# A change to a kernel

A Trainium2 kernel in raw Bass. Each change is traced through the code before it is run; then its result is given, and at the end why.

## The inputs

From the reference program:

~~~python
kernel_name = 'mk_gnn_preln_d1_gnn_r8_2806d4'
_drawn_inputs = setup_inputs
def setup_inputs(seed: int=0):
    np.random.seed(seed)
    _w = jnp.asarray
    def _rec_inputs():
        import jax
        import jax.numpy as jnp
        _gk = jax.random.key(seed)
        x = -0.000202 + 1 * jax.random.normal(jax.random.fold_in(_gk, 1), (12500, 64), jnp.float32)
        src = jax.random.randint(jax.random.fold_in(_gk, 2), (400000,), 0, 12500, jnp.int32)
        dst = jax.random.randint(jax.random.fold_in(_gk, 3), (400000,), 0, 12500, jnp.int32)
        _o = jnp.argsort(dst, stable=True)
        src = src[_o]
        dst = dst[_o]
        return (x, src, dst)
    x, src, dst = _rec_inputs()
    def _L0_gnn_setup():
        import jax, jax.numpy as jnp
        import numpy as np
        N_NODES = 12500
        N_EDGES = 200000
        IN_CH = 64
        OUT_CH = 64
        key = jax.random.key(seed)
        k1, k2, k3, k4 = jax.random.split(key, 4)
        x = jax.random.normal(k1, (N_NODES, IN_CH), dtype=jnp.float32)
        edge_index = jax.random.randint(k2, (2, N_EDGES), 0, N_NODES, dtype=jnp.int64)
        W1 = jax.random.normal(k3, (2 * IN_CH, OUT_CH), dtype=jnp.float32) * (1.0 / np.sqrt(2 * IN_CH))
        b1 = jnp.zeros((OUT_CH,), dtype=jnp.float32)
        W2 = jax.random.normal(k4, (OUT_CH, OUT_CH), dtype=jnp.float32) * (1.0 / np.sqrt(OUT_CH))
        b2 = jnp.zeros((OUT_CH,), dtype=jnp.float32)
        return {'x': x, 'edge_index': edge_index, 'W1': W1, 'b1': b1, 'W2': W2, 'b2': b2}
    _L0_gnn_all = _L0_gnn_setup()
    _L0_gnn_in = {k: v for k, v in _L0_gnn_all.items() if k in ('W1', 'b1', 'W2', 'b2')}
    del _L0_gnn_all
    return {'x': x, 'src': src, 'dst': dst, 'L0_gnn_W1': _L0_gnn_in['W1'], 'L0_gnn_b1': _L0_gnn_in['b1'], 'L0_gnn_W2': _L0_gnn_in['W2'], 'L0_gnn_b2': _L0_gnn_in['b2']}
def setup_inputs(seed=0):
    import zlib
    import numpy as np
    out = dict(_drawn_inputs(seed))
    spreads = {'L0_gnn_b1': (0.0, 0.1), 'L0_gnn_b2': (0.0, 0.1)}
    factors = {}
    for name, (base, spread) in spreads.items():
        noise = np.random.default_rng([zlib.crc32(name.encode()), seed]).standard_normal(out[name].shape)
        drawn = base * np.exp(spread * noise) if base else spread * noise
        out[name] = jnp.asarray(drawn.astype(out[name].dtype))
    for name, factor in factors.items():
        out[name] = (out[name] * factor).astype(out[name].dtype)
    return out
~~~

## The kernel

This version passes the check below. Parts that the changes do not touch are left out, as marked.

~~~python
from contextlib import ExitStack
import concourse.bass as bass
from concourse import mybir
F32 = mybir.dt.float32
BF16 = mybir.dt.bfloat16
FP16 = mybir.dt.float16
I32 = mybir.dt.int32
ALU = mybir.AluOpType
ACT = mybir.ActivationFunctionType
AX_X = mybir.AxisListType.X
FLT_MAX = 3.4028234663852886e38
EPS = 1e-5
P = 128
def edge_conv(nc, x, src, dst, W1, b1, W2, b2, out):
    N, C = x.shape
    E = src.shape[0]
    TILES = E // P
    CHUNK = 12
    RING = 18
    CHUNKS = TILES // CHUNK
    TAIL = TILES - CHUNKS * CHUNK
    assert E == P * TILES and 0 < TAIL <= 8 and TAIL % 2 == 1
    W = CHUNK * C
    GROUP = 8
    GROUPS = (CHUNK + GROUP - 1) // GROUP
    NP = 125
    NJ = N // NP
    SPARE = 96
    SPRAY = 112
    assert NP * NJ == N
    PIECES, PJ = 5, NJ // 5
    BLOCK = 160
    SAMPLES = E // BLOCK
    SCOLS = SAMPLES // NP
    assert SCOLS * NP == SAMPLES
    BLK_RING = 28
    BATCH = 10
    SEARCHES = NJ + 1
    AE_RING = 2
    ZW = 2500
    ZEROS = TILES * C // ZW
    assert ZEROS * ZW == TILES * C
    ZQ = 4
    assert ZEROS % ZQ == 0
    OUT_OF_RANGE = float(1 << 22)
    OCTET = 8
    PAGES = -(-N // (OCTET * P))
    PARTS = 3
    QUARTER = 32
    assert N - (PAGES - 1) * OCTET * P <= OCTET * QUARTER and PARTS * QUARTER <= P
    KEYS_AHEAD, MATCH_AHEAD, PICK_AHEAD, CHOOSE_AHEAD = 5, 4, 3, 2
    FREE = 2
    PRESET_AT = 5
    PREFIX = 14
    FIRST_PICK = PICK_AHEAD
    def picks_in(c):
        return FIRST_PICK <= c < CHUNKS
    def pick_number(c):
        return c - FIRST_PICK
    def picks_below(c):
        return max(0, min(c, CHUNKS) - FIRST_PICK)
    def gathered_tiles(c):
        return (CHUNK - 1 if picks_in(c) else CHUNK) if c < CHUNKS else TAIL
    def gathered_count(c):
        return 16 * sum(gathered_tiles(d) for d in range(c % RING, c + 1, RING))
    BATCHED = 13
    BATCHES = -(-(CHUNKS + 1) // BATCHED)
    SRC_RING = 3
    SPLIT_AHEAD, FLAGS_AHEAD = KEYS_AHEAD + 2, 4
    MARKS = 2 * BATCHED
    assert CHUNKS % BATCHED == 0
    PAGES_FIRST = PAGES // 2 + 1
    with ExitStack() as ctx:
        def sb(name, shape, dt=F32):
            return ctx.enter_context(nc.sbuf_tensor(name, shape, dt))
        def psum(name, shape, dt=F32):
            return ctx.enter_context(nc.psum_tensor(name, shape, dt))
        def sem(name):
            return ctx.enter_context(nc.semaphore(name))
        a_table = nc.dram_tensor("a_table", [N, C], F32).ap()
        b_table = nc.dram_tensor("b_table", [N, C], F32).ap()
        a_edges = nc.dram_tensor("a_edges", [E, C], F32).ap()
        states = nc.dram_tensor("states", [E, C], F32).ap()
        rows = sb("rows", [P, RING, W])
        a_fill = sb("a_fill", [P, AE_RING, W])
        state = sb("state", [P, 2, W])
        zt = sb("zt", [P, GROUPS, 512])
        src_idx = sb("src_idx", [P, SRC_RING, BATCHED, CHUNK], I32)
        same = sb("same", [P, TILES])
        keep = sb("keep", [P, 2, 2, BATCHED * CHUNK])
        dst_all = sb("dst_all", [P, TILES + 1], I32)
        shared = sb("shared", [P, PAGES * PARTS * OCTET * C // 2])
        xs = shared[:, 0:NJ * C].rearrange("p (j c) -> p j c", c=C)
        table = shared[:, :].bitcast(BF16).rearrange("p (g t w) -> p g t w", t=PARTS, w=OCTET * C)
        zero_rows = rows[:, PREFIX:RING, :].rearrange("p s w -> p (s w)")[:, 0:ZW]
        page = a_fill[:, :, :].rearrange("p s w -> p (s w)")[:, 0:2 * OCTET * C].rearrange(
            "p (s w) -> p s w", s=2)
        a_rows = sb("a_rows", [P, NJ, C])
        squares = sb("squares", [P, PJ * C])
        ht = sb("ht", [P, 2, 256])
        blocks = sb("blocks", [P, BLK_RING, BLOCK], I32)
        junk_act = zt[:, :, :].rearrange("p g w -> p (g w)").bitcast(mybir.dt.int8)
        ident = sb("ident", [P, P])
        ones = sb("ones", [P, P])
        w1_raw = sb("w1_raw", [P, 2, C])
        w1_diag = sb("w1_diag", [P, 2, 2, C])
        w2_diag = sb("w2_diag", [P, 2, C])
# ... lines 108 to 158 left out
        ps_m = psum("ps_m", [P, GROUPS, 512])
# ... lines 160 to 168 left out
        zero_row_set = sem("zero_row_set")
# ... lines 170 to 175 left out
        fill_step = sem("fill_step")
        max_step = sem("max_step")
# ... lines 178 to 203 left out
        same_ready = sem("same_ready")
        src_loaded = [sem(f"src_loaded{s}") for s in range(SRC_RING)]
        gathered = [sem(f"gathered{s}") for s in range(RING)]
        a_loaded = [sem(f"a_loaded{s}") for s in range(AE_RING)]
        carry_set = sem("carry_set")
        keep_ready = sem("keep_ready")
        z_ready = sem("z_ready")
        z_turned = sem("z_turned")
        relu_done = sem("relu_done")
        messages = sem("messages")
        state_stored = [sem(f"state_stored{s}") for s in range(2)]
        last_turned = sem("last_turned")
        carry_ready = sem("carry_ready")
# ... lines 217 to 242 left out
        src_lanes = src.rearrange("(p t) -> p t", p=P)
        dst_lanes = dst.rearrange("(p t) -> p t", p=P)
        dst_blocks = dst.rearrange("(b k) -> b k", k=BLOCK)
        a_lanes = a_edges.rearrange("(p t) c -> p (t c)", p=P)
        state_lanes = states.rearrange("(p t) c -> p (t c)", p=P)
        ROW_PARTS = ((0, SPRAY), (SPRAY, NP))
        def at(index, column):
            return bass.IndirectOffsetOnAxis(ap=index[:, column:column + 1], axis=0)
        def pairs(tiles):
            return [(k, min(2, tiles - k)) for k in range(0, tiles, 2)]
        def groups(tiles):
            return [(g, min(GROUP, tiles - g * GROUP)) for g in range((tiles + GROUP - 1) // GROUP)]
        block = ctx.enter_context(nc.Block())
        @block.sync
        def _(sp):
            for a, b in ROW_PARTS:
                sp.dma_start(dst_rows[a:b, :], dst.rearrange("(p k) -> p k", p=NP)[a:b, :]).then_inc(samples_loaded, 16)
            for q in range(PIECES):
                for a, b in ROW_PARTS:
                    sp.dma_start(xs[a:b, q * PJ:(q + 1) * PJ, :],
                                 x_nodes[a:b, q * PJ:(q + 1) * PJ, :]).then_inc(x_loaded[q], 16)
            def load_src(q):
                tiles = min(BATCHED * CHUNK, TILES - q * BATCHED * CHUNK)
                sp.dma_start(src_idx[:, q % SRC_RING, :, :].rearrange("p k t -> p (k t)")[:, 0:tiles],
                             src_lanes[:, q * BATCHED * CHUNK:q * BATCHED * CHUNK + tiles]
                             ).then_inc(src_loaded[q % SRC_RING], 16)
            for q in range(SRC_RING):
                load_src(q)
            sp.dma_start(dst_all[:, 1:], dst_lanes).then_inc(dst_loaded, 16)
            sp.wait_ge(zero_row_set, 1)
            for z in range(ZEROS):
                if z >= ZQ:
                    sp.wait_ge(zeros_stored[z % ZQ], 16 * (z // ZQ))
                sp.dma_start(a_lanes[:, z * ZW:(z + 1) * ZW], zero_rows).then_inc(zeros_stored[z % ZQ], 16)
            for s in range(ZQ):
                sp.wait_ge(zeros_stored[s], 16 * ZEROS // ZQ)
            sp.wait_ge(a_scattered, 16 * NJ)
            sp.wait_ge(page_part, PAGES * PARTS)
            for c in range(CHUNKS + 1):
                if c % BATCHED == 1 and SRC_RING <= c // BATCHED + 2 < BATCHES:
                    q = c // BATCHED + 2
                    over = (q - SRC_RING) * BATCHED + BATCHED - 1
                    sp.wait_ge(gathered[over % RING], gathered_count(over))
                    sp.wait_ge(keys_split, q - SRC_RING + 1)
                    load_src(q)
                tiles = CHUNK if c < CHUNKS else TAIL
                if c >= 1:
                    sp.wait_ge(fill_step, (c - 1) * CHUNK + 1)
                sp.dma_start(a_fill[:, c % AE_RING, 0:tiles * C],
                             a_lanes[:, c * W:c * W + tiles * C]).then_inc(a_loaded[c % AE_RING], 16)
            sp.wait_ge(picked, picks_below(CHUNKS) + FREE)
            sp.wait_ge(head_stored, 16)
            for a, b in ROW_PARTS:
                sp.dma_start(xs[a:b, :, :], x_nodes[a:b, :, :]).then_inc(x_again, 16)
            for g in range(NJ // BATCH):
                sp.wait_ge(out_ready, g + 1)
                for a, b in ROW_PARTS:
                    sp.dma_start(out_nodes[a:b, g * BATCH:(g + 1) * BATCH, :],
                                 a_rows[a:b, g * BATCH:(g + 1) * BATCH, :]).then_inc(out_stored, 16)
            sp.wait_ge(out_stored, 32 * (NJ // BATCH))
        @block.gpsimd
        def _(pool):
            nc.gpsimd.iota(rank_i[:, :], pattern=[[1, P + 1]], base=0, channel_multiplier=0).then_inc(pool_ranks, 1)
            nc.gpsimd.iota(page_i[:, :], pattern=[[P, PAGES]], base=0, channel_multiplier=1).then_inc(pool_ranks, 1)
            nc.gpsimd.iota(nid_i[0:NP, :], pattern=[[1, SEARCHES]], base=0, channel_multiplier=NJ).then_inc(pool_const, 1)
            nc.gpsimd.memset(ones[:, :], 1.0).then_inc(pool_step, 1)
            nc.gpsimd.memset(ident[:, :], 0.0).then_inc(pool_step, 1)
            nc.gpsimd.iota(lane_i[:, 0:1], pattern=[[0, 1]], base=-1, channel_multiplier=TILES).then_inc(pool_const, 1)
# ... lines 311 to 323 left out
            def gather_chunk(c, done=None):
                q, j = divmod(c, BATCHED)
                if j == 0:
                    pool.wait_ge(src_loaded[q % SRC_RING], (q // SRC_RING + 1) * 16)
                for t in range(gathered_tiles(c)):
                    nc.gpsimd.indirect_dma_start(
                        out=rows[:, c % RING, t * C:(t + 1) * C], out_offset=None,
                        in_=b_table, in_offset=at(src_idx[:, q % SRC_RING, j, :], t)).then_inc(done or gathered[c % RING], 16)
            def search(a, b):
                for j in range(a, min(b, SEARCHES)):
                    if j >= BLK_RING:
                        pool.wait_ge(blk_used, j - BLK_RING + 1)
                    nc.gpsimd.indirect_dma_start(
                        out=blocks[:, j % BLK_RING, :], out_offset=None,
                        in_=dst_blocks, in_offset=at(blk_idx, j)).then_inc(blk_loaded[j % BLK_RING], 16)
# ... lines 339 to 346 left out
            def scatter_a(a, b):
                for j in range(a, b):
                    nc.gpsimd.indirect_dma_start(
                        out=a_edges, out_offset=at(first_idx, j), in_=a_rows[:, j, :], in_offset=None,
                        bounds_check=E - 1, oob_is_err=False).then_inc(a_scattered, 16)
# ... lines 352 to 380 left out
        def _(act):
# ... lines 382 to 384 left out
            def count_blocks(until):
                for j in range(counted[0], until):
                    act.wait_ge(blk_loaded[j % BLK_RING], 16 * (j // BLK_RING + 1))
                    if j >= 2:
                        act.wait_ge(blk_used, j - 1)
                    nc.scalar.activation(junk_act[0:NP, j % 2 * BLOCK:(j % 2 + 1) * BLOCK], blocks[0:NP, j % BLK_RING, :],
                                         ACT.Sign, scale=-1.0, bias=nid_half[0:NP, j:j + 1],
                                         accum_out=below[0:NP, j:j + 1]).then_inc(blk_used, 1)
                counted[0] = until
            def square(q):
                act.wait_ge(centred, q + 1)
                if q >= 1:
                    act.wait_ge(var_ready, q)
                nc.scalar.activation(squares[0:NP, :], xs[0:NP, q * PJ:(q + 1) * PJ, :].rearrange("p j c -> p (j c)"),
                                     ACT.Square).then_inc(squared, 1)
            def deviation(q):
                act.wait_ge(var_ready, q + 1)
                nc.scalar.activation(stat[0:NP, q, 3, :], stat[0:NP, q, 2, :], ACT.Sqrt, scale=1.0 / C,
                                     bias=eps[0:NP, :]).then_inc(sd_ready, 1)
# ... lines 404 to 427 left out
            def load_page(g):
                first_row = g * OCTET * P
                full = min(P, (N - first_row) // OCTET)
                part = b_table[first_row:first_row + full * OCTET, :].rearrange("(l e) c -> l (e c)", e=OCTET)
                rest = (N - first_row) % OCTET if full < P else 0
                for top in range(0, PARTS * QUARTER, QUARTER) if g == PAGES - 1 else (0,):
                    act.dma_start(page[top:top + full, g % 2, :], part).then_inc(page_loaded[g % 2], 16)
                    if rest:
                        act.dma_start(page[top + full:top + full + 1, g % 2, 0:rest * C],
                                      b_table[N - rest:N, :].rearrange("(o e) c -> o (e c)", o=1)
                                      ).then_inc(page_loaded[g % 2], 16)
# ... lines 439 to 450 left out
            act.wait_ge(lane_idx_ready, 1)
            nc.scalar.activation(junk_act[:, 0:TILES], dst_all[:, 1:], ACT.Sign, scale=-1.0, bias=lane[:, 0:1],
                                 accum_out=lane[:, 1:2]).then_inc(first_count, 1)
            def flags(q):
                tiles = min(BATCHED * CHUNK, TILES - q * BATCHED * CHUNK)
                now = same[:, q * BATCHED * CHUNK:q * BATCHED * CHUNK + tiles]
                nc.scalar.activation(keep[:, q % 2, 0, 0:tiles], now, ACT.Relu)
                nc.scalar.activation(keep[:, q % 2, 1, 0:tiles], now, ACT.Copy, scale=FLT_MAX).then_inc(keep_ready, 1)
            def spread_keys(c):
                n = pick_number(c)
                q, j = divmod(c, BATCHED)
                act.wait_ge(keys_split, q + 1)
                act.wait_ge(keys_turned, n - 1 + FREE)
                nc.scalar.activation(key_diag[:, n % 2, :], ident_h[:, :], ACT.Copy,
                                     scale=key_octet[:, q % 2, 0, j:j + 1]).then_inc(keys_spread, 1)
            def mask(c):
                n = pick_number(c)
                act.wait_ge(picked, n + 1 + FREE)
                act.wait_ge(octets_marked, c // BATCHED + 1)
                act.wait_ge(chosen, n + FREE)
                for o in range(OCTET):
                    last = nc.scalar.activation(masked[:, o, :], ps_g[:, n % 2, o * C:(o + 1) * C], ACT.Copy,
                                                scale=octet_is[:, c % MARKS, o:o + 1])
                last.then_inc(octet_masked, 1)
            def step(c, k, tiles=CHUNK):
                if (c + FLAGS_AHEAD) % BATCHED == 0 and c >= BATCHED - FLAGS_AHEAD:
                    flags((c + FLAGS_AHEAD) // BATCHED)
                if picks_in(c + KEYS_AHEAD):
                    spread_keys(c + KEYS_AHEAD)
                for g, n in groups(tiles):
                    act.wait_ge(z_turned, c * GROUPS + g + 1)
                    full = n // 2 * P
                    last = nc.scalar.activation(zt[:, g, 0:full], ps_t[:, g, 0:full], ACT.Relu)
                    if n % 2:
                        last = nc.scalar.activation(zt[0:C, g, full:full + P], ps_t[0:C, g, full:full + P], ACT.Relu)
                    last.then_inc(relu_done, 1)
                if picks_in(c + CHOOSE_AHEAD):
                    mask(c + CHOOSE_AHEAD)
                act.wait_ge(max_step, c * CHUNK + tiles + 1)
                act.dma_start(state_lanes[:, c * W:c * W + tiles * C], state[:, k % 2, 0:tiles * C]
                              ).then_inc(state_stored[k % 2], 16)
            for g in range(PAGES):
                page_loads = g // 2 + 1
                if g == PAGES - 1:
                    page_loads += PARTS * (1 + (N % OCTET > 0)) - 1
                act.wait_ge(page_loaded[g % 2], 16 * page_loads)
                for t in range(PARTS):
                    if t >= 1:
                        act.wait_ge(page_left, 1 + g * (PARTS - 1) + t)
                    nc.scalar.activation(table[:, g, t, :], page[:, g % 2, :], ACT.Copy).then_inc(page_part, 1)
                if g + 2 < PAGES:
                    act.wait_ge(page_part, (g + 1) * PARTS)
                    load_page(g + 2)
            act.wait_ge(page_part, PAGES * PARTS)
            for t in range(1, PARTS):
                quarter = slice(t * QUARTER, (t + 1) * QUARTER)
                nc.scalar.activation(table[quarter, PAGES - 1, 0, :], table[quarter, PAGES - 1, t, :],
                                     ACT.Copy).then_inc(table_ready, 1)
            act.wait_ge(same_ready, 1)
            flags(0)
            act.sem_inc(octet_masked, FREE)
            act.sem_inc(keys_spread, FREE)
            for c in range(-KEYS_AHEAD, 0):
                if picks_in(c + KEYS_AHEAD):
                    spread_keys(c + KEYS_AHEAD)
            for c in range(CHUNKS):
                step(c, c)
                if c == PRESET_AT:
                    act.wait_ge(a_scattered, 16 * NJ)
                    nc.scalar.activation(a_rows[0:NP, :, :], b2_rows[0:NP, :].rearrange("p (o c) -> p o c", o=1)
                                         .to_broadcast((NP, NJ, C)), ACT.Copy, scale=-1.0).then_inc(maxima_preset, 1)
            step(CHUNKS, CHUNKS, TAIL)
            act.wait_ge(state_stored[0], 16 * (CHUNKS // 2 + 1))
            act.wait_ge(state_stored[1], 16 * (CHUNKS // 2))
        @block.tensor
        def _(pe):
            pe.wait_ge(samples_marked, 1)
            for m in range(SCOLS):
                nc.tensor.matmul(ps_s[0:NP, 0:SEARCHES], above[0:NP, m, 0:NP], ones_b[0:NP, :], start=m == 0, stop=False)
                last = nc.tensor.matmul(ps_s[0:NP, 0:SEARCHES], inside[0:NP, m, 0:NP], column[0:NP, m, :],
                                        start=False, stop=m == SCOLS - 1)
            last.then_inc(samples_counted, 1)
            pe.wait_ge(pool_const, 3)
            def turn_h(g):
                if 4 * g % PJ == 0:
                    pe.wait_ge(centred, 4 * g // PJ + 1)
                if g >= 2:
                    pe.wait_ge(ht_ready, g - 1)
                for a in range(2):
                    last = nc.tensor.transpose(ps_t[:, g % 2, a * NP:(a + 1) * NP],
                                               xs[0:NP, 4 * g + 2 * a:4 * g + 2 * a + 2, :].rearrange("p j c -> p (j c)"),
                                               ident[0:NP, 0:NP])
                last.then_inc(ht_ps, 1)
            def products(g):
                pe.wait_ge(ht_ready, g + 1)
                if g >= 2:
                    pe.wait_ge(a_ready, g - 1)
                    pe.wait_ge(b_ready, g - 1)
                for a in range(2):
                    last = nc.tensor.matmul(ps_m[0:NP, g % 2, a * 2 * P:(a + 1) * 2 * P], ht[:, g % 2, a * NP:(a + 1) * NP],
                                            w1_diag[:, :, :, :].rearrange("p h w n -> p (h w n)"), start=True, stop=True)
                last.then_inc(ab_ps, 1)
# ... lines 553 to 567 left out
            def turn_keys(c):
                n = pick_number(c)
                pe.wait_ge(keys_spread, n + 1 + FREE)
                pe.wait_ge(keys_matched, n - 1 + FREE)
                nc.tensor.matmul(ps_k[n % 2], ones_h[:, :], key_diag[:, n % 2, :], start=True, stop=True).then_inc(keys_turned, 1)
            def pick(c, pages):
                n = pick_number(c)
                half = n % 2
                if pages[0] == 0:
                    pe.wait_ge(keys_matched, n + 1 + FREE)
                    pe.wait_ge(octet_masked, n - 1 + FREE)
                for g in pages:
                    for t in range(PARTS if g < PAGES - 1 else 1):
                        last = nc.tensor.matmul(ps_g[:, half, :], key_is[:, half, g, :], table[:, g, t, :],
                                                start=(g, t) == (0, 0), stop=g == PAGES - 1)
                if pages[-1] == PAGES - 1:
                    last.then_inc(picked, 1)
            def step(c, k, tiles=CHUNK):
                for g, n in groups(tiles):
                    pe.wait_ge(z_ready, c * GROUPS + g + 1)
                    for a, m in pairs(n):
                        t = g * GROUP + a
                        last = nc.tensor.transpose(ps_t[0:m * C, g, a * C:a * C + P],
                                                   rows[:, k % RING, t * C:(t + m) * C], ident[:, :])
                    last.then_inc(z_turned, 1)
                if picks_in(c + PICK_AHEAD):
                    pick(c + PICK_AHEAD, range(PAGES_FIRST))
                for g, n in groups(tiles):
                    pe.wait_ge(relu_done, c * GROUPS + g + 1)
                    for a, m in pairs(n):
                        last = nc.tensor.matmul(ps_m[:, g, a * C:(a + m) * C], zt[0:m * C, g, a * C:a * C + P],
                                                w2_pair[0:m * C, 0:m * C], start=True, stop=True)
                    last.then_inc(messages, 1)
                if picks_in(c + KEYS_AHEAD):
                    turn_keys(c + KEYS_AHEAD)
                if picks_in(c + PICK_AHEAD):
                    pick(c + PICK_AHEAD, range(PAGES_FIRST, PAGES))
            pe.sem_inc(picked, FREE)
            pe.sem_inc(keys_turned, FREE)
            pe.wait_ge(table_ready, PARTS - 1)
            pe.wait_ge(caps_ready, 1)
            for c in range(-KEYS_AHEAD, 0):
                if picks_in(c + KEYS_AHEAD):
                    turn_keys(c + KEYS_AHEAD)
            for c in range(CHUNKS):
                step(c, c)
            step(CHUNKS, CHUNKS, TAIL)
            pe.wait_ge(max_step, CHUNKS * CHUNK + TAIL + 1)
            nc.tensor.transpose(ps_s[0:C, P:2 * P], state[:, 0, (TAIL - 1) * C:TAIL * C], ident[:, :]).then_inc(last_turned, 1)
            pe.wait_ge(carry_ready, 1)
            nc.tensor.transpose(ps_s[:, 2 * P:2 * P + C], carry_cap[:, :], ident[0:C, 0:C]).then_inc(carry_turned, 1)
        @block.vector
        def _(dve):
            steps = [0]
            def link(instruction):
                steps[0] += 1
                instruction.then_inc(dve_step, 1)
                dve.wait_ge(dve_step, steps[0])
            nc.vector.memset(w2_diag[:, :, :], 0.0).then_inc(w2_cleared, 1)
            nc.vector.memset(zero_rows, 0.0).then_inc(zero_row_set, 1)
            nc.vector.memset(eps[:, :], EPS)
            nc.vector.memset(blk_idx[:, :], 0)
            nc.vector.memset(first_idx[:, :], int(OUT_OF_RANGE))
            nc.vector.memset(last_idx[:, :], int(OUT_OF_RANGE))
            nc.vector.memset(a_rows[SPARE:, :, :], 0.0)
            nc.vector.memset(page[:, :, :], 0.0).then_inc(page_left, 1)
# ... lines 634 to 642 left out
            def nodes(values, n):
                return values[0:NP, 0:n].rearrange("p (o n) -> p o n", o=1).to_broadcast((NP, SCOLS, n))
            def samples(k, n):
                return smp[0:NP, k, :].rearrange("p (m o) -> p m o", o=1).to_broadcast((NP, SCOLS, n))
# ... lines 647 to 654 left out
            dve.wait_ge(pool_const, 3)
            nc.vector.tensor_scalar(nid_half[0:NP, :], nid_i[0:NP, :], -0.5, None, ALU.add).then_inc(consts_set, 1)
            dve.wait_ge(samples_counted, 1)
            link(nc.vector.tensor_scalar(blk[0:NP, :], ps_s[0:NP, 0:SEARCHES], -1.0, 0.0, ALU.add, ALU.max))
            nc.vector.tensor_copy(blk_idx[0:NP, :], blk[0:NP, :]).then_inc(blk_ready, 1)
            def piece(q):
                return xs[0:NP, q * PJ:(q + 1) * PJ, :]
            def spread(values):
                return values.rearrange("p (j o) -> p j o", o=1).to_broadcast((NP, PJ, C))
            def centre(q):
                dve.wait_ge(x_loaded[q], 32)
                s = stat[0:NP, q, :, :]
                link(nc.vector.tensor_reduce(s[:, 0, :], piece(q), AX_X, ALU.add))
                link(nc.vector.tensor_scalar(s[:, 1, :], s[:, 0, :], 1.0 / C, None, ALU.mult))
                nc.vector.tensor_tensor(piece(q), piece(q), spread(s[:, 1, :]), ALU.subtract).then_inc(centred, 1)
            def variance(q):
                dve.wait_ge(squared, q + 1)
                nc.vector.tensor_reduce(stat[0:NP, q, 2, :], squares[0:NP, :].rearrange("p (j c) -> p j c", c=C),
                                        AX_X, ALU.add).then_inc(var_ready, 1)
# ... lines 674 to 714 left out
            nc.vector.scalar_tensor_tensor(first_idx[0:NP, :], empty[0:NP, :], OUT_OF_RANGE, first[0:NP, 0:NJ],
                                           ALU.mult, ALU.add).then_inc(scatter_ready, 1)
            link(nc.vector.tensor_scalar(tmp_n[0:NP, :], first[0:NP, 1:SEARCHES], -1.0, 0.0, ALU.add, ALU.max))
            nc.vector.scalar_tensor_tensor(last_idx[0:NP, :], empty[0:NP, :], OUT_OF_RANGE, tmp_n[0:NP, :],
# ... lines 719 to 721 left out
            link(nc.vector.tensor_copy(lane[:, 5:6], lane_i[:, 0:1]))
            nc.vector.tensor_tensor(lane_i[:, 1:2], lane[:, 4:5], lane[:, 5:6], ALU.add).then_inc(caps_ready, 1)
            nc.vector.tensor_copy(ident_h[:, :], ident[:, :])
            link(nc.vector.tensor_copy(page_keys[:, :], page_i[:, :]))
# ... lines 726 to 737 left out
            dve.sem_inc(chosen, FREE)
            def tiles_of(c):
                return CHUNK if c < CHUNKS else TAIL
            def flag(c, kind, t):
                q, j = divmod(c, BATCHED)
                return keep[:, q % 2, kind, j * CHUNK + t:j * CHUNK + t + 1]
            def fill_ready(c):
                dve.wait_ge(a_loaded[c % AE_RING], (c // AE_RING + 1) * 16)
                dve.wait_ge(keep_ready, c // BATCHED + 1)
            def fill(c, t):
                slot = c % AE_RING
                if t == 0:
                    before = a_fill[:, 1 - slot, W - C:W]
                else:
                    before = a_fill[:, slot, (t - 1) * C:t * C]
                if c * CHUNK + t > 0:
                    dve.wait_ge(fill_step, c * CHUNK + t)
                here = a_fill[:, slot, t * C:(t + 1) * C]
                nc.vector.scalar_tensor_tensor(here, before, flag(c, 0, t), here,
                                               ALU.mult, ALU.add).then_inc(fill_step, 1)
            def add(c):
                dve.wait_ge(fill_step, c * CHUNK + tiles_of(c))
                if c < CHUNKS:
                    dve.wait_ge(gathered[c % RING], gathered_count(c))
                    if picks_in(c):
                        dve.wait_ge(chosen, pick_number(c) + 1 + FREE)
                else:
                    dve.wait_ge(ends_gathered, 16 + 16 * TAIL)
                for g, n in groups(tiles_of(c)):
                    part = slice(g * GROUP * C, (g * GROUP + n) * C)
                    nc.vector.tensor_tensor(rows[:, c % RING, part], rows[:, c % RING, part],
                                            a_fill[:, c % AE_RING, part], ALU.add).then_inc(z_ready, 1)
            def maximum(c, t):
                half = c % 2
                g, r = divmod(t, GROUP)
                if r == 0:
                    dve.wait_ge(messages, c * GROUPS + g + 1)
                if t == 0:
                    before = state[:, 1 - half, W - C:W]
                else:
                    before = state[:, half, (t - 1) * C:t * C]
                dve.wait_ge(max_step, c * CHUNK + t + 1)
                nc.vector.scalar_tensor_tensor(state[:, half, t * C:(t + 1) * C], before,
                                               flag(c, 1, t), ps_m[:, g, r * C:(r + 1) * C],
                                               ALU.min, ALU.max).then_inc(max_step, 1)
            def split_keys(q):
                half = q % 2
                column = src_idx[:, q % SRC_RING, :, CHUNK - 1]
                dve.wait_ge(src_loaded[q % SRC_RING], (q // SRC_RING + 1) * 16)
                link(nc.vector.tensor_scalar(key_bits[:, 0, :], column, 3, None, ALU.logical_shift_right))
                link(nc.vector.tensor_scalar(key_bits[:, 1, :], column, OCTET - 1, None, ALU.bitwise_and))
                if q >= 2:
                    dve.wait_ge(keys_spread, picks_below((q - 1) * BATCHED) + FREE)
                nc.vector.tensor_copy(key_octet[:, half, :, :], key_bits[:, :, :]).then_inc(keys_split, 1)
                dve.wait_ge(keys_split, q + 1)
                if q >= 2:
                    dve.wait_ge(octet_masked, picks_below((q - 1) * BATCHED) + FREE)
                nc.vector.tensor_tensor(
                    octet_is[:, half * BATCHED:(half + 1) * BATCHED, :],
                    octets[:, :].rearrange("p (k o) -> p k o", k=1).to_broadcast((P, BATCHED, OCTET)),
                    key_octet[:, half, 1, :].rearrange("p (k o) -> p k o", o=1).to_broadcast((P, BATCHED, OCTET)),
                    ALU.is_equal).then_inc(octets_marked, 1)
            def match_keys(c):
                n = pick_number(c)
                half = n % 2
                dve.wait_ge(keys_turned, n + 1 + FREE)
                dve.wait_ge(picked, n - 1 + FREE)
                nc.vector.tensor_tensor(
                    key_is[:, half, :, :],
                    ps_k[half].rearrange("p (o e) -> p o e", o=1).to_broadcast((P, PAGES, P)),
                    page_keys[:, :].rearrange("p (g o) -> p g o", o=1).to_broadcast((P, PAGES, P)),
                    ALU.is_equal).then_inc(keys_matched, 1)
            def choose(c):
                dve.wait_ge(octet_masked, pick_number(c) + 1 + FREE)
                nc.vector.tensor_reduce(rows[:, c % RING, W - C:W], masked[:, :, :].rearrange("p o c -> p c o"),
                                        AX_X, ALU.add).then_inc(chosen, 1)
            split_keys(0)
            for c in range(MATCH_AHEAD):
                if picks_in(c):
                    match_keys(c)
            LEAD = 2
            def fill_all(c):
                fill_ready(c)
                for t in range(CHUNK):
                    fill(c, t)
            for s in range(ZQ):
                dve.wait_ge(zeros_stored[s], 16 * ZEROS // ZQ)
            nc.vector.memset(state[:, 1, W - C:W], -FLT_MAX).then_inc(carry_set, 1)
            dve.wait_ge(ends_gathered, 16)
            dve.wait_ge(carry_set, 1)
            fill_all(0)
            add(0)
            fill_all(1)
            for c in range(CHUNKS):
                add(c + 1)
                if (c + SPLIT_AHEAD) % BATCHED == 0 and c + SPLIT_AHEAD < CHUNKS:
                    split_keys((c + SPLIT_AHEAD) // BATCHED)
                if picks_in(c + MATCH_AHEAD):
                    match_keys(c + MATCH_AHEAD)
                filled = tiles_of(c + 2) if c + 2 <= CHUNKS else 0
                if filled:
                    fill_ready(c + 2)
                if c >= 2:
                    dve.wait_ge(state_stored[c % 2], c // 2 * 16)
                for t in range(CHUNK + LEAD):
                    if t == CHUNK - 2 and picks_in(c + CHOOSE_AHEAD):
                        choose(c + CHOOSE_AHEAD)
                    if t < filled:
                        fill(c + 2, t)
                    if t >= LEAD:
                        maximum(c, t - LEAD)
            dve.wait_ge(state_stored[0], CHUNKS // 2 * 16)
            for t in range(TAIL):
                maximum(CHUNKS, t)
            dve.wait_ge(last_turned, 1)
            nc.vector.memset(carry[:, 0:1], -FLT_MAX)
            link(nc.vector.tensor_tensor_scan(carry[:, 1:P], caps[:, 1, 0:P - 1], ps_s[0:C, P:2 * P - 1], -FLT_MAX,
                                              ALU.min, ALU.max))
            nc.vector.tensor_tensor(carry_cap[:, :], carry[:, :], caps[:, 0, :], ALU.min).then_inc(carry_ready, 1)
            dve.wait_ge(carry_turned, 1)
            dve.wait_ge(head_loaded, 16)
            nc.vector.tensor_tensor(head_new[:, :], head[:, :], ps_s[:, 2 * P:2 * P + C], ALU.max).then_inc(head_ready, 1)
            dve.wait_ge(x_again, 32)
            for g in range(NJ // BATCH):
                dve.wait_ge(maxima[g], 16 * BATCH)
                part = a_rows[0:NP, g * BATCH:(g + 1) * BATCH, :]
                link(nc.vector.tensor_tensor(part, part, b2_rows[0:NP, :].rearrange("p (o c) -> p o c", o=1)
                                             .to_broadcast((NP, BATCH, C)), ALU.add))
                nc.vector.tensor_tensor(part, part, xs[0:NP, g * BATCH:(g + 1) * BATCH, :], ALU.add).then_inc(out_ready, 1)
_INS = ["x", "src", "dst", "L0_gnn_W1", "L0_gnn_b1", "L0_gnn_W2", "L0_gnn_b2"]
def kernel(**inputs):
# ... lines 869 to 874 left out
    for name in _INS:
        a = _np.ascontiguousarray(inputs[name])
        arrays[f"in_{name}_dram"] = a
        args.append(nc.dram_tensor(f"in_{name}_dram", a.shape, _mybir.dt.from_np(a.dtype), kind="ExternalInput").ap())
    shape = arrays["in_x_dram"].shape
    args.append(nc.dram_tensor("out_dram", shape, _mybir.dt.float32, kind="ExternalOutput").ap())
# ... lines 881 to 884 left out
~~~

## The check

Each version is built for the chip and then run in the instruction-level simulator with its race detector on. The run must end, and the outputs must be finite and agree with the reference within bounds. A version can fail by a data race, a semaphore race, a deadlock, NaN or inf, wrong values, a read of memory that it has not written, or a refusal by the build. The simulator fills memory that was never written with NaN and refuses most reads of bytes that still belong to an earlier tile.

## Change 1, to the kernel above

~~~diff
--- before.py
+++ after.py
@@ -16,12 +16,13 @@
     E = src.shape[0]
     TILES = E // P
     CHUNK = 12
-    RING = 18
+    RING = 17
     CHUNKS = TILES // CHUNK
     TAIL = TILES - CHUNKS * CHUNK
     assert E == P * TILES and 0 < TAIL <= 8 and TAIL % 2 == 1
     W = CHUNK * C
-    GROUP = 8
+    WORK_RING = 4
+    GROUP = 6
     GROUPS = (CHUNK + GROUP - 1) // GROUP
     NP = 125
     NJ = N // NP
@@ -51,7 +52,7 @@
     KEYS_AHEAD, MATCH_AHEAD, PICK_AHEAD, CHOOSE_AHEAD = 5, 4, 3, 2
     FREE = 2
     PRESET_AT = 5
-    PREFIX = 14
+    PREFIX = 13
     FIRST_PICK = PICK_AHEAD
     def picks_in(c):
         return FIRST_PICK <= c < CHUNKS
@@ -96,9 +97,14 @@
         page = a_fill[:, :, :].rearrange("p s w -> p (s w)")[:, 0:2 * OCTET * C].rearrange(
             "p (s w) -> p s w", s=2)
         a_rows = sb("a_rows", [P, NJ, C])
-        squares = sb("squares", [P, PJ * C])
+        work = sb("work", [P, (WORK_RING + 4) * W])
+        squares = work[:, BLK_RING * BLOCK:BLK_RING * BLOCK + PJ * C]
+        assert BLK_RING * BLOCK + PJ * C <= (WORK_RING + 4) * W
+        flag_rows = work[:, 0:WORK_RING * W].rearrange("p (s w) -> p s w", w=W)
+        fill_cols = work[:, WORK_RING * W:(WORK_RING + 2) * W].rearrange("p (s w) -> p s w", w=W)
+        state_cols = work[:, (WORK_RING + 2) * W:(WORK_RING + 4) * W].rearrange("p (s w) -> p s w", w=W)
         ht = sb("ht", [P, 2, 256])
-        blocks = sb("blocks", [P, BLK_RING, BLOCK], I32)
+        blocks = work[:, 0:BLK_RING * BLOCK].bitcast(I32).rearrange("p (s k) -> p s k", k=BLOCK)
         junk_act = zt[:, :, :].rearrange("p g w -> p (g w)").bitcast(mybir.dt.int8)
         ident = sb("ident", [P, P])
         ones = sb("ones", [P, P])
@@ -207,6 +213,9 @@
         a_loaded = [sem(f"a_loaded{s}") for s in range(AE_RING)]
         carry_set = sem("carry_set")
         keep_ready = sem("keep_ready")
+        flags_spread = sem("flags_spread")
+        fill_turned = sem("fill_turned")
+        state_turned = sem("state_turned")
         z_ready = sem("z_ready")
         z_turned = sem("z_turned")
         relu_done = sem("relu_done")
@@ -246,6 +255,10 @@
         a_lanes = a_edges.rearrange("(p t) c -> p (t c)", p=P)
         state_lanes = states.rearrange("(p t) c -> p (t c)", p=P)
         ROW_PARTS = ((0, SPRAY), (SPRAY, NP))
+        def by_tile(columns, g, n):
+            return columns[:, g * GROUP * C:(g * GROUP + n) * C].rearrange("p (c t) -> p t c", t=n)
+        def steps_below(c):
+            return 2 * GROUPS * c
         def at(index, column):
             return bass.IndirectOffsetOnAxis(ap=index[:, column:column + 1], axis=0)
         def pairs(tiles):
@@ -286,8 +299,10 @@
                     sp.wait_ge(keys_split, q - SRC_RING + 1)
                     load_src(q)
                 tiles = CHUNK if c < CHUNKS else TAIL
-                if c >= 1:
-                    sp.wait_ge(fill_step, (c - 1) * CHUNK + 1)
+                if c == 1:
+                    sp.wait_ge(fill_step, 1)
+                if c >= 2:
+                    sp.wait_ge(fill_turned, c - 1)
                 sp.dma_start(a_fill[:, c % AE_RING, 0:tiles * C],
                              a_lanes[:, c * W:c * W + tiles * C]).then_inc(a_loaded[c % AE_RING], 16)
             sp.wait_ge(picked, picks_below(CHUNKS) + FREE)
@@ -454,8 +469,34 @@
             def flags(q):
                 tiles = min(BATCHED * CHUNK, TILES - q * BATCHED * CHUNK)
                 now = same[:, q * BATCHED * CHUNK:q * BATCHED * CHUNK + tiles]
-                nc.scalar.activation(keep[:, q % 2, 0, 0:tiles], now, ACT.Relu)
+                heads = keep[:, q % 2, 0, 0:tiles:GROUP]
+                nc.scalar.activation(keep[:, q % 2, 0, 0:tiles], now, ACT.Copy, scale=FLT_MAX)
                 nc.scalar.activation(keep[:, q % 2, 1, 0:tiles], now, ACT.Copy, scale=FLT_MAX).then_inc(keep_ready, 1)
+                act.wait_ge(keep_ready, 2 * q + 1)
+                nc.scalar.activation(heads, ones[:, 0:-(-tiles // GROUP)], ACT.Copy, scale=-FLT_MAX).then_inc(keep_ready, 1)
+            def spread_flags(c, tiles):
+                q, j = divmod(c, BATCHED)
+                act.wait_ge(keep_ready, 2 * q + 2)
+                flags_of = keep[:, q % 2, 0, j * CHUNK:j * CHUNK + tiles]
+                for g, n in groups(tiles):
+                    last = nc.scalar.activation(
+                        flag_rows[:, c % WORK_RING, g * GROUP * C:(g * GROUP + n) * C].rearrange("p (c t) -> p c t", t=n),
+                        flags_of[:, g * GROUP:g * GROUP + n].rearrange("p (c t) -> p c t", c=1).to_broadcast((P, C, n)),
+                        ACT.Copy)
+                last.then_inc(flags_spread, 1)
+            def turn_fill(c, tiles):
+                act.wait_ge(a_loaded[c % AE_RING], (c // AE_RING + 1) * 16)
+                if c >= 2:
+                    act.wait_ge(z_ready, (c - 1) * GROUPS)
+                    act.wait_ge(fill_step, steps_below(c - 1) + 1)
+                for g, n in groups(tiles):
+                    last = nc.scalar.activation(
+                        by_tile(fill_cols[:, c % 2, :], g, n),
+                        a_fill[:, c % AE_RING, g * GROUP * C:(g * GROUP + n) * C].rearrange("p (t c) -> p t c", c=C),
+                        ACT.Copy)
+                last.then_inc(fill_turned, 1)
+            def tiles_of(c):
+                return CHUNK if c < CHUNKS else TAIL
             def spread_keys(c):
                 n = pick_number(c)
                 q, j = divmod(c, BATCHED)
@@ -486,7 +527,18 @@
                     last.then_inc(relu_done, 1)
                 if picks_in(c + CHOOSE_AHEAD):
                     mask(c + CHOOSE_AHEAD)
-                act.wait_ge(max_step, c * CHUNK + tiles + 1)
+                if c + 3 <= CHUNKS:
+                    spread_flags(c + 3, tiles_of(c + 3))
+                    turn_fill(c + 3, tiles_of(c + 3))
+                act.wait_ge(max_step, steps_below(c) + 2 * len(groups(tiles)) + 1)
+                if c >= 2:
+                    act.wait_ge(state_stored[k % 2], c // 2 * 16)
+                for g, n in groups(tiles):
+                    last = nc.scalar.activation(
+                        state[:, k % 2, g * GROUP * C:(g * GROUP + n) * C].rearrange("p (t c) -> p t c", c=C),
+                        by_tile(state_cols[:, c % 2, :], g, n), ACT.Copy)
+                last.then_inc(state_turned, 1)
+                act.wait_ge(state_turned, c + 1)
                 act.dma_start(state_lanes[:, c * W:c * W + tiles * C], state[:, k % 2, 0:tiles * C]
                               ).then_inc(state_stored[k % 2], 16)
             for g in range(PAGES):
@@ -513,6 +565,9 @@
             for c in range(-KEYS_AHEAD, 0):
                 if picks_in(c + KEYS_AHEAD):
                     spread_keys(c + KEYS_AHEAD)
+            for c in range(3):
+                spread_flags(c, CHUNK)
+                turn_fill(c, CHUNK)
             for c in range(CHUNKS):
                 step(c, c)
                 if c == PRESET_AT:
@@ -595,7 +650,8 @@
                 for g, n in groups(tiles):
                     pe.wait_ge(relu_done, c * GROUPS + g + 1)
                     for a, m in pairs(n):
-                        last = nc.tensor.matmul(ps_m[:, g, a * C:(a + m) * C], zt[0:m * C, g, a * C:a * C + P],
+                        here = ps_m[:, g, 0:n * C].rearrange("p (c t) -> p t c", t=n)[:, a:a + m, :]
+                        last = nc.tensor.matmul(here, zt[0:m * C, g, a * C:a * C + P],
                                                 w2_pair[0:m * C, 0:m * C], start=True, stop=True)
                     last.then_inc(messages, 1)
                 if picks_in(c + KEYS_AHEAD):
@@ -612,7 +668,7 @@
             for c in range(CHUNKS):
                 step(c, c)
             step(CHUNKS, CHUNKS, TAIL)
-            pe.wait_ge(max_step, CHUNKS * CHUNK + TAIL + 1)
+            pe.wait_ge(state_turned, CHUNKS + 1)
             nc.tensor.transpose(ps_s[0:C, P:2 * P], state[:, 0, (TAIL - 1) * C:TAIL * C], ident[:, :]).then_inc(last_turned, 1)
             pe.wait_ge(carry_ready, 1)
             nc.tensor.transpose(ps_s[:, 2 * P:2 * P + C], carry_cap[:, :], ident[0:C, 0:C]).then_inc(carry_turned, 1)
@@ -624,7 +680,7 @@
                 instruction.then_inc(dve_step, 1)
                 dve.wait_ge(dve_step, steps[0])
             nc.vector.memset(w2_diag[:, :, :], 0.0).then_inc(w2_cleared, 1)
-            nc.vector.memset(zero_rows, 0.0).then_inc(zero_row_set, 1)
+            nc.vector.memset(zero_rows, -FLT_MAX).then_inc(zero_row_set, 1)
             nc.vector.memset(eps[:, :], EPS)
             nc.vector.memset(blk_idx[:, :], 0)
             nc.vector.memset(first_idx[:, :], int(OUT_OF_RANGE))
@@ -741,22 +797,30 @@
             def flag(c, kind, t):
                 q, j = divmod(c, BATCHED)
                 return keep[:, q % 2, kind, j * CHUNK + t:j * CHUNK + t + 1]
+            def last_row(columns):
+                return by_tile(columns, GROUPS - 1, GROUP)[:, GROUP - 1, :]
             def fill_ready(c):
-                dve.wait_ge(a_loaded[c % AE_RING], (c // AE_RING + 1) * 16)
-                dve.wait_ge(keep_ready, c // BATCHED + 1)
-            def fill(c, t):
-                slot = c % AE_RING
-                if t == 0:
-                    before = a_fill[:, 1 - slot, W - C:W]
+                dve.wait_ge(flags_spread, c + 1)
+                dve.wait_ge(fill_turned, c + 1)
+            def fill_head(c, g, n):
+                here = by_tile(fill_cols[:, c % 2, :], g, n)[:, 0, :]
+                if c == 0 and g == 0:
+                    before = a_fill[:, AE_RING - 1, W - C:W]
+                elif g == 0:
+                    before = last_row(fill_cols[:, 1 - c % 2, :])
                 else:
-                    before = a_fill[:, slot, (t - 1) * C:t * C]
-                if c * CHUNK + t > 0:
-                    dve.wait_ge(fill_step, c * CHUNK + t)
-                here = a_fill[:, slot, t * C:(t + 1) * C]
-                nc.vector.scalar_tensor_tensor(here, before, flag(c, 0, t), here,
-                                               ALU.mult, ALU.add).then_inc(fill_step, 1)
+                    before = by_tile(fill_cols[:, c % 2, :], g - 1, GROUP)[:, GROUP - 1, :]
+                if c + g > 0:
+                    dve.wait_ge(fill_step, steps_below(c) + 2 * g)
+                nc.vector.scalar_tensor_tensor(here, before, flag(c, 1, g * GROUP), here,
+                                               ALU.min, ALU.max).then_inc(fill_step, 1)
+            def fill_scan(c, g, n):
+                part = slice(g * GROUP * C, (g * GROUP + n) * C)
+                dve.wait_ge(fill_step, steps_below(c) + 2 * g + 1)
+                nc.vector.tensor_tensor_scan(fill_cols[:, c % 2, part], flag_rows[:, c % WORK_RING, part],
+                                             fill_cols[:, c % 2, part], -FLT_MAX, ALU.min, ALU.max).then_inc(fill_step, 1)
             def add(c):
-                dve.wait_ge(fill_step, c * CHUNK + tiles_of(c))
+                dve.wait_ge(fill_step, steps_below(c) + 2 * len(groups(tiles_of(c))))
                 if c < CHUNKS:
                     dve.wait_ge(gathered[c % RING], gathered_count(c))
                     if picks_in(c):
@@ -765,21 +829,23 @@
                     dve.wait_ge(ends_gathered, 16 + 16 * TAIL)
                 for g, n in groups(tiles_of(c)):
                     part = slice(g * GROUP * C, (g * GROUP + n) * C)
-                    nc.vector.tensor_tensor(rows[:, c % RING, part], rows[:, c % RING, part],
-                                            a_fill[:, c % AE_RING, part], ALU.add).then_inc(z_ready, 1)
-            def maximum(c, t):
-                half = c % 2
-                g, r = divmod(t, GROUP)
-                if r == 0:
-                    dve.wait_ge(messages, c * GROUPS + g + 1)
-                if t == 0:
-                    before = state[:, 1 - half, W - C:W]
+                    here = rows[:, c % RING, part].rearrange("p (t c) -> p t c", c=C)
+                    nc.vector.tensor_tensor(here, here, by_tile(fill_cols[:, c % 2, :], g, n), ALU.add).then_inc(z_ready, 1)
+            def max_head(c, g, n):
+                dve.wait_ge(messages, c * GROUPS + g + 1)
+                here = ps_m[:, g, 0:n * C].rearrange("p (c t) -> p t c", t=n)[:, 0, :]
+                if g == 0:
+                    before = last_row(state_cols[:, 1 - c % 2, :])
                 else:
-                    before = state[:, half, (t - 1) * C:t * C]
-                dve.wait_ge(max_step, c * CHUNK + t + 1)
-                nc.vector.scalar_tensor_tensor(state[:, half, t * C:(t + 1) * C], before,
-                                               flag(c, 1, t), ps_m[:, g, r * C:(r + 1) * C],
+                    before = by_tile(state_cols[:, c % 2, :], g - 1, GROUP)[:, GROUP - 1, :]
+                dve.wait_ge(max_step, steps_below(c) + 2 * g + 1)
+                nc.vector.scalar_tensor_tensor(here, before, flag(c, 1, g * GROUP), here,
                                                ALU.min, ALU.max).then_inc(max_step, 1)
+            def max_scan(c, g, n):
+                part = slice(g * GROUP * C, (g * GROUP + n) * C)
+                dve.wait_ge(max_step, steps_below(c) + 2 * g + 2)
+                nc.vector.tensor_tensor_scan(state_cols[:, c % 2, part], flag_rows[:, c % WORK_RING, part],
+                                             ps_m[:, g, 0:n * C], -FLT_MAX, ALU.min, ALU.max).then_inc(max_step, 1)
             def split_keys(q):
                 half = q % 2
                 column = src_idx[:, q % SRC_RING, :, CHUNK - 1]
@@ -815,14 +881,14 @@
             for c in range(MATCH_AHEAD):
                 if picks_in(c):
                     match_keys(c)
-            LEAD = 2
             def fill_all(c):
                 fill_ready(c)
-                for t in range(CHUNK):
-                    fill(c, t)
+                for g, n in groups(CHUNK):
+                    fill_head(c, g, n)
+                    fill_scan(c, g, n)
             for s in range(ZQ):
                 dve.wait_ge(zeros_stored[s], 16 * ZEROS // ZQ)
-            nc.vector.memset(state[:, 1, W - C:W], -FLT_MAX).then_inc(carry_set, 1)
+            nc.vector.memset(last_row(state_cols[:, 1, :]), -FLT_MAX).then_inc(carry_set, 1)
             dve.wait_ge(ends_gathered, 16)
             dve.wait_ge(carry_set, 1)
             fill_all(0)
@@ -834,21 +900,24 @@
                     split_keys((c + SPLIT_AHEAD) // BATCHED)
                 if picks_in(c + MATCH_AHEAD):
                     match_keys(c + MATCH_AHEAD)
-                filled = tiles_of(c + 2) if c + 2 <= CHUNKS else 0
+                filled = dict(groups(tiles_of(c + 2))) if c + 2 <= CHUNKS else {}
                 if filled:
                     fill_ready(c + 2)
                 if c >= 2:
-                    dve.wait_ge(state_stored[c % 2], c // 2 * 16)
-                for t in range(CHUNK + LEAD):
-                    if t == CHUNK - 2 and picks_in(c + CHOOSE_AHEAD):
-                        choose(c + CHOOSE_AHEAD)
-                    if t < filled:
-                        fill(c + 2, t)
-                    if t >= LEAD:
-                        maximum(c, t - LEAD)
-            dve.wait_ge(state_stored[0], CHUNKS // 2 * 16)
-            for t in range(TAIL):
-                maximum(CHUNKS, t)
+                    dve.wait_ge(state_turned, c - 1)
+                for g, n in groups(CHUNK):
+                    if g in filled:
+                        fill_head(c + 2, g, filled[g])
+                    max_head(c, g, n)
+                    if g in filled:
+                        fill_scan(c + 2, g, filled[g])
+                    max_scan(c, g, n)
+                if picks_in(c + CHOOSE_AHEAD):
+                    choose(c + CHOOSE_AHEAD)
+            dve.wait_ge(state_turned, CHUNKS - 1)
+            for g, n in groups(TAIL):
+                max_head(CHUNKS, g, n)
+                max_scan(CHUNKS, g, n)
             dve.wait_ge(last_turned, 1)
             nc.vector.memset(carry[:, 0:1], -FLT_MAX)
             link(nc.vector.tensor_tensor_scan(carry[:, 1:P], caps[:, 1, 0:P - 1], ps_s[0:C, P:2 * P - 1], -FLT_MAX,
~~~

### Trace

1. Hunks in order.
 - Constants: RING 18→17, WORK_RING=4, GROUP 8→6, PREFIX 14→13.
 - One `work` tensor replaces `squares` and `blocks`, and also holds flag_rows, fill_cols and state_cols.
 - Three semaphores: flags_spread, fill_turned, state_turned. Helpers by_tile and steps_below.
 - SP: reloads of a_fill wait on fill_turned.
 - ACT: flags rewritten, spread_flags and turn_fill added, state copied from state_cols before the store, three chunks primed.
 - PE: matmul output strided in ps_m; the last transpose waits state_turned.
 - DVE: a_edges preset is -FLT_MAX; fill and maximum become a head plus a scan; choose moves to the loop end; waits on state_stored become waits on state_turned.

2. Sizes. E=400000 gives TILES=3125, CHUNKS=260, TAIL=5, W=768. GROUPS=ceil(12/6)=2, as before, so ps_m, ps_t and zt keep their shapes. Six tiles use 384 of 512 columns. The tail is one group of 5, so `c * GROUPS + g + 1` stays right at c=260. zero_rows takes slots 13..16, 3072 floats against 2500. The work tensor grows the two old buffers from 23040 to 24576 bytes while rows shrinks by 3072, so SBUF falls by 1536 bytes per partition.

3. Aliasing in work: blocks 0..4479, squares 4480..5759, flag_rows 0..3071, fill_cols 3072..4607, state_cols 4608..6143. Can a new write meet an old use? ACT itself reads blocks in count_blocks, after `act.wait_ge(blk_loaded[...])`, and each read raises blk_used. Its flag_rows and fill_cols writes come later in its stream; a wait for blk_used ahead of them would be in left-out lines. DVE reads squares in variance; ACT's deviation waits `var_ready, q + 1`. The DVE memset of state_cols slot 1 overlaps squares, but comes after DVE has waited, in a left-out line, for sd_ready, which ACT raises behind its wait for the last var_ready. The calls of count_blocks and deviation are in left-out lines; nothing printed contradicts this.

4. Flags. keep gets same*FLT_MAX in both kinds, and `heads` (0:tiles:6) becomes -FLT_MAX. Does the overwrite race with the first Copy? `act.wait_ge(keep_ready, 2 * q + 1)` is met by the second Copy, behind the first on one FIFO. Counts: q=0 waits 1 and ends at 2; q=20 waits 41 and ends at 42; spread_flags waits 2q+2. The last q has tiles=5: one head, `ones[:, 0:1]`. Who wrote ones? Pool's memset, early. The code that carries pool_step onward is partly left out; DVE waits pool_const 3, and ACT waits same_ready before flags.

5. Reuse of keep: flags(2) runs at c=22 over slot 0, chunks 0..12. ACT step 21 waited for every maximum of chunk 21, so DVE has left those flags. flags(1) runs at c=9, spread_flags(13) at c=10. flags(20) runs at c=256, spread_flags(260) at c=257. In time.

6. Fill arithmetic. Old: before*0/1 + here on a zero base. New: max(min(before, ±FLT_MAX), here) on a -FLT_MAX base. For same=+1, here=-FLT_MAX, the result is before; for same=-1 it is the scattered row. The scan in (c t) order meets flag -FLT_MAX at every t=0, so it restarts from the head value already joined with the previous group. Across channels nothing leaks. Lane starts take `a_fill[:, AE_RING - 1, W - C:W]`, covered by `ends_gathered, 16`; the setting of dst_all's column 0 is left out. The maximum uses the same form.

7. fill_step. Chunk 0: head(0,0) no wait →1, scan waits 1→2, head(0,1) waits 2→3, scan→4; add waits 4. Chunk 1 head waits 4. Chunk 130 starts at 520. Tail starts at 1040, ends at 1042, and add(260) waits 1042. max_step carries an offset of 1 in left-out lines, as the old waits also required; head waits 4c+2g+1, scan one more, ACT waits 4c+5, and 1043 for the tail. Consistent.

8. fill_cols reuse. turn_fill(c) overwrites chunk c-2's slot. Readers are add(c-2), closed by z_ready≥2(c-1), and fill_head(c-1,0) reading the last row, closed by fill_step≥4(c-1)+1. For c=2: z_ready 2, fill_step 5. Closed.

9. flag_rows reuse. At step c, slot (c+3)%4 held chunk c-1; ACT waited max_step for c-1 at the end of step c-1, which follows all scans of it. Closed.

10. a_fill reuse. Load 1 waits fill_step 1 (the lane-start row has been read); load c≥2 waits fill_turned≥c-1, meaning chunk c-2 was copied. add no longer reads a_fill. Closed.

11. Is there a cycle? Priming: turn_fill(0) needs load 0; DVE head(0,0) needs flags_spread 1 and fill_turned 1; load 1 follows; turn_fill(1); turn_fill(2) needs add(0) and head(1,0). add(0) needs chunk 0's fill steps, gathered and ends. DVE's earlier match_keys(3) needs spread_keys(3), which ACT issues before the priming. In step c, ACT's turn_fill(c+3) waits add(c+1) and head(c+2,0), which DVE reaches before max_head(c,0). Those need chosen(c+1), issued in iteration c-1; keys_turned(c+4), from PE step c-1; and state_turned c-1, from ACT step c-2. None waits on the rest of ACT step c. choose(c+2) at the loop end follows mask(c+2), placed before the max_step wait. No cycle.

12. State. state_cols[c%2] is overwritten after state_turned≥c-1, so chunk c-2 was copied. ACT waits state_stored≥16(c//2) before rewriting state: c=2 waits 16, c=260 waits 2080, matching prior stores. The DMA waits state_turned c+1. The PE transpose reads state slot 0 tile 4 after 261. DVE max_head(260) reads slot 1 of chunk 259. The removed state memset has a replacement in state_cols, read only at its last row.

13. PSUM. The matmul output is [128, m, 64] with steps 1 and n, inside one bank, no accumulation, so repeated start=True clears bits, not data. DVE now also writes ps_m heads in fp32; can PE collide? The same bank gets chunk c+1 only after relu_done(c+1), which ACT issues after max_step of c. Each DVE op has one PSUM input. Whether the builder accepts 3-D output against a 2-D moving operand is not stated by the Trainium skill; element counts agree (128, or 64 in the odd tail).

14. Ring of 17. gathered_count follows RING. Prefix 0..12 avoids zero slots 13..16. Pool's slot release is left out, and is presumably written in terms of RING; choose(c+2) touches a slot whose previous chunk is 15 back and done.

15. Weighing: no printed line opens a race, a cycle or a wrong value. The riskiest access is turn_fill's overwrite of fill_cols, closed by `act.wait_ge(fill_step, steps_below(c - 1) + 1)` with the z_ready wait. Residual doubt lies in left-out lines and the strided matmul output. The forecast is a pass.

Verdict before the run: it passes the check (chance of passing: 77 in 100).

### Result

The version passed the check. It also gave the right result on a Trainium2 chip.

## Why change 1 passed

A near version failed with a data race:

~~~text
RaceCondition: Single-core race (core 0)
WRITE(work) without proper synchronization with prior op READ(work) which is DVE instruction #212, but this WRITE is only synchronized with DVE instructions through #211.
[cut]
~~~

From that version to this one:

~~~diff
--- before.py
+++ after.py
@@ -489,4 +489,5 @@
                 if c >= 2:
                     act.wait_ge(z_ready, (c - 1) * GROUPS)
+                    act.wait_ge(fill_step, steps_below(c - 1) + 1)
                 for g, n in groups(tiles):
                     last = nc.scalar.activation(
~~~

The tightest spot is `fill_cols`, two slots inside `work`, which ACT must not rewrite while DVE still reads the old rows. Before `turn_fill(c)` may write slot `c % 2`, chunk c-2 has two readers on DVE: `add(c - 2)`, and `fill_head(c-1, 0)`, whose `before` is `last_row(fill_cols[:, 1 - c % 2, :])`.

`act.wait_ge(z_ready, (c - 1) * GROUPS)` covers only the first. `act.wait_ge(fill_step, steps_below(c - 1) + 1)` covers the second: chunk c-1 starts at 4(c-1), and its first head raises the count by one.

The near version lacks exactly that line, and its message says a WRITE(work) is synchronized with DVE only through #211 while #212 reads `work`. DVE issues `add(0)` directly before `fill_all(1)`, so likely #211 is the last add of chunk 0, #212 is the head of chunk 1, and the write is `turn_fill(2)`: z_ready 2 is met, while fill_step 5 was not required. The message does not name the pair.

The rule comes from the message and the code: a write must wait for the last reader of the slot, and ACT and DVE are ordered only by semaphores, as the Trainium skill's architecture page says. This version ran right on a chip; the near version on a chip: not run.

The trace in hindsight. Step 8 decided it: it named both readers and the counts z_ready 2 and fill_step 5, which recount correctly, and step 15 ranked the overwrite that the line guards as the riskiest access.

Step 3 is false at "The DVE memset of state_cols slot 1 overlaps squares": the memset writes only `last_row`, every sixth float from 5765 to 6143 of `work`, while squares end at 5759. The slot overlaps, the memset does not.

Steps 3, 4, 6, 7 and 14 leaned on left-out lines, and step 14's "presumably" is a guess about Pool's slot release. The result settles step 13's doubt, that the build accepts the strided matmul output, and shows no failure from the unseen lines.

To carry over. When a scan carries its last row into the next chunk, list the carry read among the readers of the old slot: before another engine rewrites that slot, its waits must cover the next chunk's first step as well as the slot's ordinary consumer.
